# A change to a kernel

A Trainium2 kernel in raw Bass. Each change is traced through the code before it is run; then its result is given, and at the end why.

## The inputs

From the reference program:

~~~python
kernel_name = 'mk_xattn_ffn_d1_seqx_r8_7d802f'
~~~

The reference program's inputs, by name, type and shape:

~~~text
x: float32 [8, 56, 128]
ctx_768: float32 [8, 1500, 96]
L0_xattn_Wq: float32 [128, 512]
L0_xattn_Wk: float32 [96, 512]
L0_xattn_Wv: float32 [96, 512]
L0_xattn_Wout: float32 [512, 128]
L0_xattn_bout: float32 [128]
L0_ffn_clip_x: float32 [1]
L0_ffn_clip_down: float32 [1]
L0_ffn_w_gate: float32 [352, 128]
L0_ffn_w_up: float32 [352, 128]
L0_ffn_w_down: float32 [128, 352]
~~~

## The kernel

This version passes the check below. Parts that the changes do not touch are left out, as marked.

~~~python
import concourse.bass as bass
from concourse import mybir
from contextlib import ExitStack
F32 = mybir.dt.float32
F32R = mybir.dt.float32r
BF16 = mybir.dt.bfloat16
I8 = mybir.dt.int8
ACT = mybir.ActivationFunctionType
ALU = mybir.AluOpType
AX = mybir.AxisListType
B, S, D = 8, 56, 128
M, C = 1500, 96
H, DH = 8, 64
F = 352
KT = 125
T = M // KT
HQ = H * S
G = 4
GQ = HQ // G
MC = 500
NM = M // MC
CHUNKS = G * NM
PAIRS = B // 2
TOK = 2 * S
ALLTOK = B * S
LAG = 3
NATIVE = (5, 11)
SPLIT = tuple(t for t in range(T) if t not in NATIVE)
NS, NN = len(SPLIT), len(NATIVE)
HALF_S = NS // 2
FIRST_CHUNK_PLAN = (0, 1, 1, 1, 1, 1, 1, 2, 2, 2)
FULL_HEADS = 3
HP = H // 2
RING = 4
SCALE = DH ** -0.5
EPS = 1e-5
QMAX = 127.0
HALVES = [slice(0, ALLTOK // 2), slice(ALLTOK // 2, ALLTOK)]
FT = [(0, 128), (128, 128), (256, 96)]
def chunks_at(b, t):
    if t >= T - 2:
        return [(b + 2, t - (T - 2))] if b + 2 < B else []
    if b + 1 >= B:
        return []
    if b == 0:
        return [(1, c) for c in range(sum(FIRST_CHUNK_PLAN[:t]), sum(FIRST_CHUNK_PLAN[:t + 1]))]
    return [(b + 1, t + 2)]
def splits_before(n):
    return NS * (n // T) + sum(t < n % T for t in SPLIT)
def program(nc, x_d, ctxT_d, ctx_d, wqT_d, wkT_d, wvT_d, wout_d, misc_d, wg_d, wu_d, wd_d, out_d):
    stack = ExitStack()
    with stack:
        def sb(name, shape, dt=F32):
            return stack.enter_context(nc.sbuf_tensor(name, shape, dt))
        def ps(name, cols=512, dt=F32):
            return stack.enter_context(nc.psum_tensor(name, [128, cols], dt))
        def sem(name):
            return stack.enter_context(nc.semaphore(name))
        ident = sb("ident", [128, 128])
# ... lines 60 to 63 left out
        wvo = sb("wvo", [C, 2, HP, D])
        misc = sb("misc", [128, D + 2])
        sig127 = sb("sig127", [128, 2])
        ident_sig = [sb(f"ident_sig{k}", [128, 128]) for k in range(2)]
        x_in = sb("x_in", [TOK, PAIRS, D])
        xb = sb("xb", [TOK, PAIRS, D])
# ... lines 70 to 74 left out
        minus_half = sb("minus_half", [TOK, PAIRS])
# ... lines 76 to 78 left out
        x1 = sb("x1", [TOK, PAIRS, D])
        xh = sb("xh", [TOK, PAIRS, D])
        stats2, mv2 = sb("stats2", [TOK, 6]), sb("mv2", [TOK, 2])
        veps2, rstd2, nt2 = sb("veps2", [TOK, 1]), sb("rstd2", [TOK, 1]), sb("nt2", [TOK, 1])
        q_hi = sb("q_hi", [C + 1, B, HQ], F32R)
        q_lo = sb("q_lo", [C, B, HQ], F32R)
        ctxT_in = [sb(f"ctxT_in{p}", [C, M]) for p in range(2)]
        ctxT_hi = [sb(f"ctxT_hi{p}", [C + 1, M], F32R) for p in range(3)]
# ... lines 87 to 97 left out
        inv_t = sb("inv_t", [C, HQ // 32])
        inv = sb("inv", [C, HQ])
        attn = sb("attn", [C, H, 2, S])
        wg, wu = sb("wg", [128, 3, D]), sb("wu", [128, 3, D])
        wd = sb("wd", [D, F])
        wg_q, wu_q = sb("wg_q", [128, 3, D], BF16), sb("wu_q", [128, 3, D], BF16)
        wd_q = sb("wd_q", [D, F], BF16)
# ... lines 105 to 108 left out
        wscale, winv = sb("wscale", [128, 7]), sb("winv", [128, 7])
        xmax = sb("xmax", [TOK, PAIRS])
        xmax1 = sb("xmax1", [TOK, 1])
        xs = sb("xs", [128, 3])
        xscale = sb("xscale", [128, 6])
# ... lines 114 to 128 left out
        p_n = ps("p_n", NM * 512)
        p_s = [p_sw[:, 512 * i:512 * i + 512] for i in range(2)]
        p_mb = [p_m[:, 512 * i:512 * i + 512] for i in range(NM)]
        p_nb = [p_n[:, 512 * i:512 * i + 512] for i in range(NM)]
        p_o, p_x = p_nb[0:2], p_nb[2]
# ... lines 134 to 141 left out
        xh_banks = [p_o[0], p_s[1]]
        y_banks = [p_o[0], p_o[1]]
        names = """
            x0_loaded x_loaded vo_loaded misc_loaded ffn_loaded filler_made warm_made ident_made consts_made ones_made
            ln_step ln0_step pow_made xn_made xnT_made xnT_copied wqk_made wqk_copied wvo_made wvo_copied clip_exp clip_step
            first_q_made first_q_hi_made first_q_full_made ctxT0_hi_made ctxT0_rest_made ctxT1_hi_made first_ctxT_lo_made first_ctx_hi_made
            first_q_lo_made first_chunk_made first_max_made xn0_made shift_made xb_made q_made q_hi_made q_full_made q_lo_made last_q_lo_made row_made ctxT_hi_made ctxT_lo_made ctx_hi_made ctx_lo_made
            max_scored chunk_max_made max_made scored exp_made lo_made pv_done norm_step attn_made last_attn_made
            projected x1_made x1_kept ln2_step veps2_made pow2_made x_centred xh_made
            w_step w_quantised sig_spread wT_made wT_copied
            xhT_made x1T_made x1T_copied xmax3_step xmax_step xmax_spread xscale_made x8_made x_quantised
            gate_made up_made up2_made silu_made h_made last_h_made h_step hmax_ready hmax_spread hs_made
# ... lines 154 to 164 left out
        def key_piece(k):
            return slice(k * MC, (k + 1) * MC)
        def wait_ctxT_hi(eng, b, k):
            if b == 0 and k == 0:
                eng.wait_ge(s.ctxT0_hi_made, 1)
            elif b == 0:
                eng.wait_ge(s.ctxT0_rest_made, k)
            elif b == 1:
                eng.wait_ge(s.ctxT1_hi_made, k + 1)
            else:
                eng.wait_ge(s.ctxT_hi_made, NM * (b - 2) + k + 1)
        def wait_ctxT_lo(eng, b):
            if b == 0:
                eng.wait_ge(s.first_ctxT_lo_made, NM)
            else:
                eng.wait_ge(s.ctxT_lo_made, NM * b)
        def wait_ctxT_in(eng, b):
            if b % 2:
                eng.wait_ge(ctxT_loaded[1], 16 * (b // 2 + 1))
            else:
                eng.wait_ge(ctxT_loaded[0], 16 * (b // 2))
        @block.sync
        def _(sp):
            def load_ctxT(b):
                sp.dma_start(ctxT_in[b % 2][:, :], ctxT_d[b, :, :]).then_inc(ctxT_loaded[b % 2], 16)
            def load_ctx(b):
                sp.dma_start(ctx_in[b % 2][:, :, :].rearrange("k t c -> k (t c)"), ctx_d[b, :, 0:NS * C])\
                    .then_inc(ctx_loaded[b % 2], 16)
            def load_nat(b):
                sp.dma_start(ctx_nat[b % 2][:, :, 0:C],
                             ctx_d[b, :, NS * C:T * C].rearrange("k (t c) -> k t c", c=C)).then_inc(nat_loaded[b % 2], 16)
            def move_max(b, g):
                sp.wait_ge(s.max_made, G * (b - 1) + g + 1)
                sp.dma_start(q_hi[C:C + 1, b, g * GQ:(g + 1) * GQ].bitcast(F32),
                             maxima[b % 2][:, g:g + 1]).then_inc(max_moved[b % 2], 16)
# ... lines 200 to 240 left out
        def _(pool):
# ... lines 242 to 280 left out
            for n in range(T * B):
# ... lines 282 to 305 left out
                if n == T + 11:
                    pool.tensor_copy(ident16[:, :], ident[:, :]).then_inc(s.ident_made, 1)
                    pool.wait_ge(s.ident_made, 3)
                if b % 2 and b >= 3 and t == 1:
                    pool.wait_ge(s.veps2_made, (b - 1) // 2)
                    pool.tensor_tensor(rstd2[:, :], veps2[:, :], minus_half[:, 0:1], ALU.pow)\
                        .then_inc(s.pow2_made, 1)
            pool.wait_ge(s.veps2_made, PAIRS)
            pool.tensor_tensor(rstd2[:, :], veps2[:, :], minus_half[:, 0:1], ALU.pow).then_inc(s.pow2_made, 1)
            pool.wait_ge(s.silu_made, 3)
            pool.wait_ge(s.up2_made, 1)
# ... lines 317 to 319 left out
        def _(act):
# ... lines 321 to 324 left out
            for k in range(2):
# ... lines 326 to 329 left out
                if k == 0:
                    act.wait_ge(s.xnT_made, 1)
                    act.activation(xnT[:, 0:TOK], p_mb[2][:, 0:TOK], ACT.Copy, scale=-0.5).then_inc(s.xnT_copied, 1)
            for g in range(2):
                act.wait_ge(s.first_q_made, g + 1)
                act.activation(q_hi[0:C, 0, g * GQ:(g + 1) * GQ], first_q[g], ACT.Copy).then_inc(s.first_q_hi_made, 1)
            act.wait_ge(s.first_q_made, G)
            act.activation(q_hi[0:C, 0, 2 * GQ:HQ], p_x[0:C, 0:2 * GQ], ACT.Copy).then_inc(s.first_q_hi_made, 2)
            act.activation(e_full[0:C, 0, 2 * GQ:HQ], p_x[0:C, 0:2 * GQ], ACT.Copy).then_inc(s.first_q_full_made, 1)
            for g in range(2):
# ... lines 340 to 347 left out
            def row_copy(k, cols):
                act.wait_ge(s.row_made, k + 1)
                act.activation(q_hi[C:C + 1, 0, cols], row_banks[3 * k][C:C + 1, cols], ACT.Copy)\
                    .then_inc(max_moved[0], 8 * G)
            def split_q(h):
                q_psum = q_banks[h][0:C, S:ALLTOK]
                act.wait_ge(s.q_made, h + 1)
                act.activation(q_hi[0:C, 1:B, h * S:(h + 1) * S], q_psum.rearrange("p (b i) -> p b i", i=S), ACT.Copy)\
                    .then_inc(s.q_hi_made, 1)
                if h < FULL_HEADS:
                    act.activation(q_full[h], q_psum, ACT.Copy).then_inc(s.q_full_made, 1)
            def ctxT1_hi(k):
                if k == 0:
                    wait_ctxT_in(act, 1)
                act.activation(ctxT_hi[1][0:C, key_piece(k)], ctxT_in[1][:, key_piece(k)], ACT.Copy)\
                    .then_inc(s.ctxT1_hi_made, 1)
# ... lines 364 to 370 left out
            def split_ctxT_hi(b, k):
                if k == 0:
                    wait_ctxT_in(act, b)
                    if b >= 3:
                        act.wait_ge(s.scored, T * (b - 2))
                act.activation(ctxT_hi[b % 3][0:C, key_piece(k)], ctxT_in[b % 2][:, key_piece(k)], ACT.Copy)\
                    .then_inc(s.ctxT_hi_made, 1)
            def split_ctx_hi(b, k):
                if k == 0:
                    act.wait_ge(ctx_loaded[b % 2], 16 * (b // 2 + 1))
                    if b >= 2:
                        act.wait_ge(s.pv_done, T * (b - 1))
                tiles = slice(k * HALF_S, (k + 1) * HALF_S)
                act.activation(ctx_hi[b % 2][:, tiles, 0:C], ctx_in[b % 2][:, tiles, :], ACT.Copy)\
                    .then_inc(s.ctx_hi_made, 1)
            for n in range(T * B):
# ... lines 387 to 395 left out
                if b == 1 and t == 2:
                    act.wait_ge(s.misc_loaded, 16)
                    act.activation(sig127[:, :], misc[:, D:D + 2], ACT.Exp, scale=-1.0).then_inc(s.clip_exp, 1)
                act.wait_ge(s.scored, n + 1)
                if n >= RING:
# ... lines 401 to 418 left out
            for k in range(2):
                act.activation(ident_sig[k][:, :], ident[:, :], ACT.Copy, scale=sig127[:, k:k + 1])\
                    .then_inc(s.sig_spread, 1)
            for k, dst in enumerate((wgT[:, :], wuT[:, :], wdT[:, :, :])):
                src = p_mb[k].bitcast(BF16)
                act.wait_ge(s.wT_made, k + 1)
                if k < 2:
                    act.activation(dst, src[:, 0:F], ACT.Copy).then_inc(s.wT_copied, 1)
                else:
                    act.activation(dst[:, 0:2, :], src[:, 0:2 * D].rearrange("p (f n) -> p f n", n=D), ACT.Copy)
                    act.activation(dst[0:96, 2, :], src[0:96, 2 * D:3 * D], ACT.Copy).then_inc(s.wT_copied, 1)
            act.activation(warm[:, :], sig127[0:1, :], ACT.Silu)
            act.wait_ge(s.x1T_made, 1)
            act.activation(x1T[:, :], p_s[0][:, 0:ALLTOK], ACT.Copy).then_inc(s.x1T_copied, 1)
            act.wait_ge(s.xmax_step, 6)
            others = HALVES[1]
            act.activation(x8[:, others], xh_banks[1][:, others], ACT.Copy, scale=xs[:, 2:3]).then_inc(s.x8_made, 1)
            act.wait_ge(s.xscale_made, 1)
            for k, cols in enumerate(HALVES):
                act.wait_ge(s.gate_made, k + 1)
# ... lines 439 to 446 left out
            act.wait_ge(s.gate_made, 4)
            act.activation(silu[:, 1, :], g_banks[1][:, 0:ALLTOK], ACT.Silu, scale=xscale[:, 1:2]).then_inc(s.silu_made, 1)
            act.wait_ge(s.h_made, 4)
            act.wait_ge(s.hs_made, 1)
            act.activation(h8[:, 1, :], hh[:, 1, 0:ALLTOK], ACT.Copy, scale=hs[:, 2:3]).then_inc(s.h8_made, 1)
            act.wait_ge(s.h8_made, 1)
            act.activation(hq[:, 1, :], h8[:, 1, :], ACT.Copy).then_inc(s.h1_quantised, 1)
            act.wait_ge(s.y_step, 3)
            act.dma_start(out_d[:, HALVES[1]], y[:, HALVES[1]]).then_inc(s.out_stored, 16)
        @block.vector
        def _(dve):
# ... lines 458 to 491 left out
            def first_chunk(k):
                dve.wait_ge(s.max_scored, k + 1)
                dve.reduce_max(chunk_max[:, 0, k:k + 1], p_mb[k][0:GQ, 0:MC], AX.X).then_inc(s.first_chunk_made, 1)
# ... lines 495 to 503 left out
            def first_max(g):
                dve.wait_ge(s.max_scored, NM * (g + 1))
                banks = (p_m, p_n)[g % 2][0:GQ, :].rearrange("p (k c) -> p k c", k=NM)
                dve.reduce_max(maxima[0][:, g:g + 1], banks[:, :, 0:MC], AX.XY).then_inc(s.first_max_made, 1)
            def split_q_lo(h):
                dve.wait_ge(s.q_hi_made, h + 1)
                heads_q = slice(h * S, (h + 1) * S)
                dve.tensor_tensor(q_lo[:, 1:B, heads_q],
                                  q_banks[h][0:C, S:ALLTOK].rearrange("p (b i) -> p b i", i=S),
                                  q_hi[0:C, 1:B, heads_q], ALU.subtract).then_inc(s.last_q_lo_made, 1)
            def split_ctxT_lo(b, k):
                wait_ctxT_hi(dve, b, k)
                if k == 0 and b >= 2:
                    dve.wait_ge(s.scored, T * (b - 1))
                dve.tensor_tensor(ctxT_lo[b % 2][:, key_piece(k)], ctxT_in[b % 2][:, key_piece(k)],
                                  ctxT_hi[b % 3][0:C, key_piece(k)], ALU.subtract).then_inc(s.ctxT_lo_made, 1)
            def split_ctx_lo(b, k):
                if b == 0:
                    dve.wait_ge(s.first_ctx_hi_made, 1)
                else:
                    dve.wait_ge(s.ctx_hi_made, 2 * (b - 1) + k + 1)
                if k == 0 and b >= 2:
                    dve.wait_ge(s.pv_done, T * (b - 1))
                tiles = slice(k * HALF_S, (k + 1) * HALF_S)
                dve.tensor_tensor(ctx_lo[b % 2][:, tiles, :], ctx_in[b % 2][:, tiles, :], ctx_hi[b % 2][:, tiles, 0:C],
                                  ALU.subtract).then_inc(s.ctx_lo_made, 1)
            def chunk(b, c):
                dve.wait_ge(s.max_scored, CHUNKS * b + c + 1)
                dve.reduce_max(chunk_max[:, c // NM, c % NM:c % NM + 1], p_mb[c % NM][0:GQ, 0:MC], AX.X)\
                    .then_inc(s.chunk_max_made, 1)
            def group(b, g):
                dve.wait_ge(s.chunk_max_made, CHUNKS * (b - 1) + NM * g + NM)
                dve.reduce_max(maxima[b % 2][:, g:g + 1], chunk_max[:, g, :], AX.X).then_inc(s.max_made, 1)
            for g in range(1, G):
                first_max(g)
            def normalise(b, par, step):
                done = 5 * b
                if step == 0:
                    dve.wait_ge(s.pv_done, T * b + T)
                    dve.transpose(den_t[:, :], p_o[par][C:128, 0:HQ]).then_inc(s.norm_step, 1)
                elif step == 1:
                    dve.wait_ge(s.norm_step, done + 1)
# ... lines 546 to 551 left out
                        .then_inc(s.norm_step, 1)
                else:
                    dve.wait_ge(s.norm_step, done + 5)
                    dve.tensor_tensor(attn[:, :, par, :], p_o[par][0:C, 0:HQ].rearrange("p (h i) -> p h i", i=S),
                                      inv[:, :].rearrange("p (h i) -> p h i", i=S), ALU.mult)\
                        .then_inc(s.attn_made, 1)
            def normalise_last():
                step = norm_half
                n_blocks = HQ // 64
                halves = [(k, slice(k * (HQ // 2), (k + 1) * (HQ // 2)), slice(k * n_blocks, (k + 1) * n_blocks),
                           slice(k * (H // 2), (k + 1) * (H // 2))) for k in range(2)]
                def columns(k, cols, blocks, heads):
                    dve.transpose(den_t[:, cols], p_o[1][C:128, cols]).then_inc(step[k], 1)
                def invert():
                    for k in range(2):
                        dve.wait_ge(step[k], 1)
                    for r in range(0, C, 32):
                        dve.reciprocal(inv_t[r:r + 32, :], den_t[:, :].rearrange("p (k j) -> p k j", j=32)[:, :, 0])\
                            .then_inc(step[0], 1)
                def rows(k, cols, blocks, heads):
                    dve.wait_ge(step[0], 4)
                    dve.transpose(inv[:, cols], inv_t[:, blocks].unsqueeze(2).to_broadcast([C, n_blocks, 32]))\
                        .then_inc(step[k], 1)
                def scale(k, cols, blocks, heads):
                    dve.wait_ge(step[k], 5 - 3 * k)
                    dve.tensor_tensor(attn[:, heads, 1, :], p_o[1][0:C, cols].rearrange("p (h i) -> p h i", i=S),
                                      inv[:, cols].rearrange("p (h i) -> p h i", i=S), ALU.mult)\
                        .then_inc(s.last_attn_made, 1)
                dve.wait_ge(s.pv_done, T * B)
                columns(*halves[0])
                columns(*halves[1])
                invert()
                for half in halves:
                    rows(*half)
                    scale(*half)
            def residual(p, step):
                if step == 0:
                    dve.wait_ge(s.projected, p + 1)
                    if p == 0:
                        dve.wait_ge(s.xb_made, 1)
                    dve.tensor_tensor(x1_now[:, :], p_x[0:TOK, 0:D],
                                      xb[:, p, :], ALU.add)\
                        .then_inc(s.x1_made, 1)
                elif step == 1:
                    dve.wait_ge(s.x1_made, p + 1)
                    dve.bn_stats(stats2[:, :], x1_now[:, :]).then_inc(s.ln2_step, 1)
                elif step == 2:
                    dve.wait_ge(s.ln2_step, 4 * p + 1)
                    dve.tensor_scalar(x1[:, p, :], x1_now[:, :], 1.0, None, ALU.mult).then_inc(s.x1_kept, 1)
                    dve.bn_aggr(mv2[:, :], stats2[:, :]).then_inc(s.ln2_step, 1)
                else:
                    dve.wait_ge(s.ln2_step, 4 * p + 2)
                    dve.tensor_scalar(veps2[:, :], mv2[:, 1:2], EPS, None, ALU.add).then_inc(s.veps2_made, 1)
            def layernorm2(p):
                dve.tensor_scalar(x1_now[:, :], x1_now[:, :], mv2[:, 0:1], None, ALU.subtract)\
                    .then_inc(s.x_centred, 1)
                dve.wait_ge(s.pow2_made, p + 1)
                newton_one(dve, rstd2[:, :], nt2[:, :], veps2[:, :], s.ln2_step, 4 * p + 2)
                dve.wait_ge(s.x_centred, p + 1)
                dve.tensor_scalar(xh[:, p, :], x1_now[:, :], rstd2[:, :], -0.5, ALU.mult, ALU.mult).then_inc(s.xh_made, 1)
            def quantise_weights():
                dve.wait_ge(s.ffn_loaded, 80)
                for k, w in ((0, wg), (3, wu)):
                    dve.reduce_max(wmax[:, k:k + 2], w[:, 0:2, :], AX.X, apply_absolute_value=True)
                    dve.reduce_max(wmax[0:96, k + 2:k + 3], w[0:96, 2, :], AX.X, apply_absolute_value=True)
                dve.reduce_max(wmax[:, 6:7], wd[:, :], AX.X, apply_absolute_value=True).then_inc(s.w_step, 1)
                dve.wait_ge(s.w_step, 2)
                dve.tensor_scalar(wscale[:, :], wmax[:, :], 1.0 / QMAX, None, ALU.mult).then_inc(s.w_step, 1)
                dve.wait_ge(s.w_step, 3)
                dve.reciprocal(winv[:, :], wscale[:, :]).then_inc(s.w_step, 1)
                dve.wait_ge(s.w_step, 4)
                jobs = [(w[0:fn, f, :], q[0:fn, f, :], winv[0:fn, k + f:k + f + 1], slice((k + f) * D, (k + f + 1) * D))
                        for k, w, q in ((0, wg, wg_q), (3, wu, wu_q)) for f, (_, fn) in enumerate(FT)]
                jobs += [(wd[:, :], wd_q[:, :], winv[:, 6:7], slice(6 * D, 6 * D + F))]
                for w, q, r, cols in jobs:
                    dve.tensor_scalar(w8[0:w.shape[0], cols], w, r, None, ALU.mult).then_inc(s.w_step, 1)
                for n, (w, q, r, cols) in enumerate(jobs):
                    dve.wait_ge(s.w_step, 5 + n)
                    dve.tensor_copy(q, w8[0:w.shape[0], cols]).then_inc(s.w_quantised, 1)
            for b in range(B):
# ... lines 632 to 635 left out
                for t in range(T):
# ... lines 637 to 663 left out
                        split_ctx_lo(1, 0)
                    if b == 1 and t == 0:
                        split_ctx_lo(1, 1)
                    if b % 2 == 0 and b and t >= T - 3:
                        for step in ((0,), (1,), (2, 3))[t - (T - 3)]:
                            residual((b - 2) // 2, step)
                    if b % 2 and b >= 3 and t == 9:
                        layernorm2((b - 3) // 2)
                if b == B - 1:
                    quantise_weights()
            dve.reduce_max(xmax[:, 0:3], xh[:, 0:3, :], AX.X, apply_absolute_value=True).then_inc(s.xmax3_step, 1)
            dve.wait_ge(s.xmax3_step, 1)
            dve.reduce_max(xmax[:, 2:3], xmax[:, 0:3], AX.X).then_inc(s.xmax_step, 1)
            normalise_last()
            dve.wait_ge(s.projected, PAIRS)
            dve.bn_stats(stats2[:, :], p_x[0:TOK, 0:D]).then_inc(s.ln2_step, 1)
            dve.wait_ge(s.ln2_step, 4 * PAIRS - 3)
            dve.bn_aggr(mv2[:, :], stats2[:, :]).then_inc(s.ln2_step, 1)
            dve.wait_ge(s.ln2_step, 4 * PAIRS - 2)
            dve.tensor_scalar(veps2[:, :], mv2[:, 1:2], EPS, None, ALU.add).then_inc(s.veps2_made, 1)
            dve.tensor_scalar(x1_now[:, :], p_x[0:TOK, 0:D], mv2[:, 0:1], None, ALU.subtract).then_inc(s.xmax_step, 1)
            dve.wait_ge(s.xmax_step, 2)
            dve.reduce_max(xmax1[:, :], x1_now[:, :], AX.X, apply_absolute_value=True).then_inc(s.xmax_step, 1)
            dve.wait_ge(s.pow2_made, PAIRS)
            newton_one(dve, rstd2[:, :], nt2[:, :], veps2[:, :], s.ln2_step, 4 * (PAIRS - 1) + 2)
            dve.tensor_scalar(xmax[:, 3:4], xmax1[:, :], rstd2[:, :], -0.5, ALU.mult, ALU.mult).then_inc(s.xmax_step, 1)
            dve.tensor_scalar(xh[:, PAIRS - 1, :], x1_now[:, :], rstd2[:, :], -0.5, ALU.mult, ALU.mult)\
                .then_inc(s.xh_made, 1)
            dve.tensor_copy(x1[:, PAIRS - 1, :], p_x[0:TOK, 0:D]).then_inc(s.x1_kept, 1)
            dve.wait_ge(s.xmax_spread, 1)
            dve.reduce_max(xs[:, 1:2], p_mb[0][:, 0:2 * TOK], AX.X).then_inc(s.xmax_step, 1)
            dve.wait_ge(s.xmax_step, 5)
            dve.reciprocal(xs[:, 2:3], xs[:, 1:2]).then_inc(s.xmax_step, 1)
            dve.tensor_scalar(xscale[:, :], wscale[:, 0:6], xs[:, 1:2], None, ALU.mult).then_inc(s.xscale_made, 1)
            own, others = HALVES
            dve.wait_ge(s.xmax_step, 6)
            dve.wait_ge(s.xhT_made, 1)
            dve.tensor_scalar(x8[:, own], xh_banks[0][:, own], xs[:, 2:3], None, ALU.mult).then_inc(s.xmax_step, 1)
            dve.wait_ge(s.xmax_step, 7)
            dve.tensor_copy(xq[:, own], x8[:, own]).then_inc(s.x_quantised, 1)
            dve.wait_ge(s.x8_made, 1)
            dve.tensor_copy(xq[:, others], x8[:, others]).then_inc(s.x_quantised, 1)
            def multiply(f, cols, n_silu, n_up):
                fn = FT[f][1]
                dve.wait_ge(s.up_made, n_up)
                dve.wait_ge(s.silu_made, n_silu)
                dve.scalar_tensor_tensor(hh[0:fn, f, cols], u_banks[f][0:fn, cols], xscale[0:fn, 3 + f:4 + f],
                                         silu[0:fn, f, cols], ALU.mult, ALU.mult).then_inc(s.h_made, 1)
            def largest(k, f):
                fn = FT[f][1]
                dve.reduce_max(hh[0:fn, 1, ALLTOK + k:ALLTOK + k + 1], hh[0:fn, f, 0:ALLTOK], AX.X,
                               apply_absolute_value=True).then_inc(s.h_step, 1)
            multiply(0, own, 1, 1)
            multiply(0, others, 2, 1)
# ... lines 718 to 725 left out
            dve.wait_ge(s.h_step, 2)
            dve.reduce_max(hmax1[:, :], hh[:, 1, :], AX.X, apply_absolute_value=True).then_inc(s.hmax_ready, 1)
            dve.wait_ge(s.hmax_spread, 1)
            dve.reduce_max(hs[:, 1:2], p_o[0][:, 0:128], AX.X).then_inc(s.h_step, 1)
# ... lines 730 to 746 left out
        def _(pe):
            def busy(n, bank):
                for _ in range(n):
                    pe.matmul(bank[:, :], filler[:, :].to_broadcast([128, 128]),
                              filler[:, :].to_broadcast([128, 512]), start=True, stop=True)
# ... lines 752 to 783 left out
            def max_chunk(b, c):
                g, k = c // NM, c % NM
                if g == 0:
                    wait_ctxT_hi(pe, b, k)
                if b == 1 and k == 0:
                    pe.wait_ge(s.q_hi_made, 2 * g + 2)
                if b == 1 and c < 2:
                    pe.wait_ge(s.last_q_lo_made, c + 2)
                done = CHUNKS * (b - 1) + c - NM + 1
                if done > 0:
                    pe.wait_ge(s.chunk_max_made, done)
                pe.matmul(p_mb[k][0:GQ, 0:MC], q_hi[0:C, b, g * GQ:(g + 1) * GQ],
                          ctxT_hi[b % 3][0:C, key_piece(k)], start=True, stop=True).then_inc(s.max_scored, 1)
            def scores(n):
                b, t = divmod(n, T)
                if t == 0:
                    wait_ctxT_lo(pe, b)
                    if b == 0:
                        pe.wait_ge(s.first_q_lo_made, 1)
                        pe.wait_ge(s.q_full_made, FULL_HEADS)
                if n == 1:
                    pe.wait_ge(s.last_q_lo_made, 1)
                if n >= 2:
                    pe.wait_ge(s.exp_made, 2 * (n - 1))
                keys = slice(t * KT, (t + 1) * KT)
                o = p_s[n % 2][0:KT, 0:HQ]
                pe.matmul(o, ctxT_lo[b % 2][:, keys], q_hi[0:C, b, :], start=True, stop=False)
                pe.matmul(o, ctxT_hi[b % 3][0:C, keys], q_lo[:, b, :], start=False, stop=False)
                if t == 0:
                    pe.wait_ge(max_moved[b % 2], 16 * G * (b // 2 + 1))
                pe.matmul(o, ctxT_hi[b % 3][:, keys], q_hi[:, b, :], start=False, stop=True).then_inc(s.scored, 1)
            def weighted(n):
                b, t = divmod(n, T)
                k, o = n % RING, p_o[b % 2]
                if t == 0:
                    if b == 1:
                        pe.wait_ge(s.last_q_lo_made, H - FULL_HEADS)
                    elif b >= 2:
                        pe.wait_ge(s.attn_made, b - 1)
                    if b == 2:
                        pe.wait_ge(s.wvo_copied, 2)
                if t in NATIVE:
                    j = NATIVE.index(t)
                    if j == 0:
                        pe.wait_ge(nat_loaded[b % 2], 16 * (b // 2 + 1))
                    pe.wait_ge(s.exp_made, 2 * n + 2)
                    pe.matmul(o[:, 0:HQ], ctx_nat[b % 2][:, j, :], e_full[:, k, :], start=(t == 0), stop=(t == T - 1),
                              skip_group_check=True).then_inc(s.pv_done, 1)
                    return
                j = SPLIT.index(t)
                if j % HALF_S == 0:
                    pe.wait_ge(s.ctx_lo_made, 2 * b + j // HALF_S + 1)
                pe.wait_ge(s.exp_made, 2 * n + 1)
                pe.matmul(o[:, 0:HQ], ctx_hi[b % 2][:, j, :], e_hi[:, k, :], start=(t == 0), stop=False,
                          skip_group_check=True)
                pe.matmul(o[0:C, 0:HQ], ctx_lo[b % 2][:, j, :], e_hi[:, k, :], start=False, stop=False,
                          skip_group_check=True)
                pe.wait_ge(s.lo_made, splits_before(n) + 1)
                pe.matmul(o[:, 0:HQ], ctx_hi[b % 2][:, j, :], e_lo[:, k, :], start=False, stop=(t == T - 1),
                          skip_group_check=True).then_inc(s.pv_done, 1)
            def project(p):
                pe.wait_ge(s.attn_made, 2 * p + 2)
                for h in range(H):
                    last = pe.matmul(p_x[0:TOK, 0:D], attn[:, h, :, :].rearrange("c b i -> c (b i)"), wvo[:, h % 2, h // 2, :],
                                     start=(h == 0), stop=(h == H - 1))
                last.then_inc(s.projected, 1)
            def project_last(p):
                pe.wait_ge(s.x1_made, p)
                pe.matmul(p_x[0:TOK, 0:D], ident[0:TOK, 0:TOK], xb[:, p, :], start=True, stop=False)
                for h in range(H):
                    pe.wait_ge(s.last_attn_made, 1 + h // 4)
                    last = pe.matmul(p_x[0:TOK, 0:D], attn[:, h, :, :].rearrange("c b i -> c (b i)"), wvo[:, h % 2, h // 2, :],
                                     start=False, stop=(h == H - 1))
                last.then_inc(s.projected, 1)
            def weights_vo():
                pe.wait_ge(s.vo_loaded, 32)
                pe.wait_ge(s.attn_made, 1)
                for j in range(HP):
                    for k, bank in enumerate((p_o[0], p_x)):
                        rows = slice(k * DH, (k + 1) * DH)
                        last = pe.matmul(bank[0:C, j * D:(j + 1) * D], wvT[rows, j, :], wout[rows, j, :],
                                         start=True, stop=True)
                last.then_inc(s.wvo_made, 1)
            def transpose_weights(k):
                o = p_mb[k].bitcast(BF16)
                for f, (f0, fn) in enumerate(FT):
                    if k < 2:
                        last = pe.transpose(o[:, f0:f0 + fn], (wg_q, wu_q)[k][0:fn, f, :], ident16[0:fn, 0:fn])
                    else:
                        last = pe.transpose(o[0:fn, f * D:(f + 1) * D], wd_q[:, f0:f0 + fn], ident16[:, :])
                last.then_inc(s.wT_made, 1)
            def query(h):
                if h < 2:
                    pe.wait_ge(s.first_q_full_made, 3)
                    pe.wait_ge(s.xnT_copied, 2)
                elif h < 4:
                    pe.wait_ge(s.q_full_made, h - 1)
                elif h < 6:
                    pe.wait_ge(s.first_max_made, G - 1)
                else:
                    pe.wait_ge(s.first_max_made, G)
                pe.matmul(q_banks[h][0:C, S:ALLTOK], wqk[:, h % 2, h // 2, :], xnT[:, S:ALLTOK], start=True, stop=True)\
                    .then_inc(s.q_made, 1)
            def row(g):
                return pe.matmul(row_banks[g][C:C + 1, g * GQ:(g + 1) * GQ], maxima[0][:, g:g + 1], ident[0:GQ, 0:GQ],
                                 start=True, stop=True)
# ... lines 890 to 909 left out
            for g in range(G - 1):
                if g == 0:
                    pe.wait_ge(s.first_max_made, G - 1)
                last = row(g)
            last.then_inc(s.row_made, 1)
            query(4)
            pe.wait_ge(s.ones_made, 3)
            pe.wait_ge(s.first_max_made, G)
            row(G - 1).then_inc(s.row_made, 1)
            for n in range(T * B):
# ... lines 920 to 926 left out
                scores(n)
                for nb, c in chunks_at(b, t):
                    max_chunk(nb, c)
                if b % 2 == 0 and b and t == 8:
                    project((b - 2) // 2)
                if b == 0 and t < 3:
                    query(5 + t)
# ... lines 934 to 936 left out
                    weighted(n - LAG)
            for n in range(T * B - LAG, T * B):
                weighted(n)
            pe.wait_ge(s.w_quantised, 7)
            for k in range(3):
                transpose_weights(k)
            pe.wait_ge(s.xh_made, PAIRS - 1)
            pe.wait_ge(s.x1_kept, PAIRS - 1)
            for p in range(PAIRS - 1):
                pe.transpose(xh_banks[p // 2][:, p * TOK:(p + 1) * TOK], xh[:, p, :], ident[0:TOK, 0:TOK])
                pe.transpose(p_s[0][:, p * TOK:(p + 1) * TOK], x1[:, p, :], ident[0:TOK, 0:TOK])
            pe.wait_ge(s.wT_copied, 3)
            pe.wait_ge(s.xmax_step, 1)
            pe.wait_ge(s.sig_spread, 2)
            pe.matmul(p_mb[0][:, 0:TOK], xmax[:, 2:3].to_broadcast([TOK, 128]), ident_sig[0][0:TOK, 0:TOK],
                      start=True, stop=True)
            busy(3, p_mb[1])
            project_last(PAIRS - 1)
            busy(10, p_mb[1])
            pe.wait_ge(s.xmax_step, 4)
            pe.matmul(p_mb[0][:, TOK:2 * TOK], xmax[:, 3:4].to_broadcast([TOK, 128]), ident_sig[0][0:TOK, 0:TOK],
                      start=True, stop=True).then_inc(s.xmax_spread, 1)
            pe.wait_ge(s.xh_made, PAIRS)
            pe.transpose(xh_banks[1][:, (PAIRS - 1) * TOK:PAIRS * TOK], xh[:, PAIRS - 1, :], ident[0:TOK, 0:TOK])\
                .then_inc(s.xhT_made, 1)
            pe.wait_ge(s.x1_kept, PAIRS)
            pe.transpose(p_s[0][:, (PAIRS - 1) * TOK:PAIRS * TOK], x1[:, PAIRS - 1, :], ident[0:TOK, 0:TOK])\
                .then_inc(s.x1T_made, 1)
            busy(6, p_mb[1])
            pe.wait_ge(s.x1T_copied, 1)
            def gate(f):
                f0, fn = FT[f]
                pe.matmul(g_banks[f][0:fn, 0:ALLTOK], wgT[:, f0:f0 + fn], xq[:, :], start=True, stop=True)\
                    .then_inc(s.gate_made, 1)
            def up(f):
                f0, fn = FT[f]
                pe.matmul(u_banks[f][0:fn, 0:ALLTOK], wuT[:, f0:f0 + fn], xq[:, :], start=True, stop=True)\
                    .then_inc(s.up_made, 1)
            for k, cols in enumerate(HALVES):
                pe.wait_ge(s.x_quantised, k + 1)
                pe.matmul(g0_banks[k][:, cols], wgT[:, 0:128], xq[:, cols], start=True, stop=True).then_inc(s.gate_made, 1)
            up(0)
            gate(2)
            for k in (1, 0):
                last = pe.matmul(u2_banks[k][0:96, HALVES[k]], wuT[:, 256:F], xq[:, HALVES[k]], start=True, stop=True)
            last.then_inc(s.up_made, 1)
            gate(1)
            up(1)
# ... lines 985 to 1000 left out
def newton(dve, r, t, v, step, n):
    dve.tensor_tensor(t, r, r, ALU.mult).then_inc(step, 1)
    dve.wait_ge(step, n + 1)
    dve.tensor_tensor(t, t, v, ALU.mult).then_inc(step, 1)
    dve.wait_ge(step, n + 2)
    dve.scalar_tensor_tensor(r, t, 3.0, r, ALU.subtract, ALU.mult).then_inc(step, 1)
    dve.wait_ge(step, n + 3)
def newton_one(dve, r, t, v, step, n):
    dve.scalar_tensor_tensor(t, r, r, v, ALU.mult, ALU.mult).then_inc(step, 1)
    dve.wait_ge(step, n + 1)
    dve.scalar_tensor_tensor(r, t, 3.0, r, ALU.subtract, ALU.mult).then_inc(step, 1)
    dve.wait_ge(step, n + 2)
def kernel(x, ctx_768, L0_xattn_Wq, L0_xattn_Wk, L0_xattn_Wv, L0_xattn_Wout, L0_xattn_bout,
# ... lines 1014 to 1034 left out
    args = [nc.dram_tensor(k, v.shape, mybir.dt.from_np(v.dtype), kind="ExternalInput").ap() for k, v in arrays.items()]
    out = nc.dram_tensor("out_d", (D, ALLTOK), F32, kind="ExternalOutput").ap()
# ... lines 1037 to 1041 left out
~~~

## The check

Each version is built for the chip and then run in the instruction-level simulator with its race detector on. The run must end, and the outputs must be finite and agree with the reference within bounds. A version can fail by a data race, a semaphore race, a deadlock, NaN or inf, wrong values, a read of memory that it has not written, or a refusal by the build. The simulator fills memory that was never written with NaN and refuses most reads of bytes that still belong to an earlier tile.

## Change 1, to the kernel above

~~~diff
--- before.py
+++ after.py
@@ -80,6 +80,9 @@
         xh = sb("xh", [TOK, PAIRS, D])
         stats2, mv2 = sb("stats2", [TOK, 6]), sb("mv2", [TOK, 2])
         veps2, rstd2, nt2 = sb("veps2", [TOK, 1]), sb("rstd2", [TOK, 1]), sb("nt2", [TOK, 1])
+        late_stats, late_mv = sb("late_stats", [TOK, 6]), sb("late_mv", [TOK, 2])
+        late_veps, late_rstd, late_nt = sb("late_veps", [TOK, 1]), sb("late_rstd", [TOK, 1]), sb("late_nt", [TOK, 1])
+        late_x, late_max = sb("late_x", [TOK, D]), sb("late_max", [TOK, 1])
         q_hi = sb("q_hi", [C + 1, B, HQ], F32R)
         q_lo = sb("q_lo", [C, B, HQ], F32R)
         ctxT_in = [sb(f"ctxT_in{p}", [C, M]) for p in range(2)]
@@ -98,6 +101,7 @@
         inv_t = sb("inv_t", [C, HQ // 32])
         inv = sb("inv", [C, HQ])
         attn = sb("attn", [C, H, 2, S])
+        attn_late = sb("attn_late", [C, H, 2, S])
         wg, wu = sb("wg", [128, 3, D]), sb("wu", [128, 3, D])
         wd = sb("wd", [D, F])
         wg_q, wu_q = sb("wg_q", [128, 3, D], BF16), sb("wu_q", [128, 3, D], BF16)
@@ -147,7 +151,7 @@
             first_q_made first_q_hi_made first_q_full_made ctxT0_hi_made ctxT0_rest_made ctxT1_hi_made first_ctxT_lo_made first_ctx_hi_made
             first_q_lo_made first_chunk_made first_max_made xn0_made shift_made xb_made q_made q_hi_made q_full_made q_lo_made last_q_lo_made row_made ctxT_hi_made ctxT_lo_made ctx_hi_made ctx_lo_made
             max_scored chunk_max_made max_made scored exp_made lo_made pv_done norm_step attn_made last_attn_made
-            projected x1_made x1_kept ln2_step veps2_made pow2_made x_centred xh_made
+            projected x1_made x1_kept ln2_step veps2_made pow2_made x_centred xh_made late_projected late_kept late_step late_veps_made late_pow late_xh_made
             w_step w_quantised sig_spread wT_made wT_copied
             xhT_made x1T_made x1T_copied xmax3_step xmax_step xmax_spread xscale_made x8_made x_quantised
             gate_made up_made up2_made silu_made h_made last_h_made h_step hmax_ready hmax_spread hs_made
@@ -306,11 +310,21 @@
                 if n == T + 11:
                     pool.tensor_copy(ident16[:, :], ident[:, :]).then_inc(s.ident_made, 1)
                     pool.wait_ge(s.ident_made, 3)
-                if b % 2 and b >= 3 and t == 1:
+                if b in (3, 5) and t == 1:
                     pool.wait_ge(s.veps2_made, (b - 1) // 2)
                     pool.tensor_tensor(rstd2[:, :], veps2[:, :], minus_half[:, 0:1], ALU.pow)\
                         .then_inc(s.pow2_made, 1)
-            pool.wait_ge(s.veps2_made, PAIRS)
+            pool.wait_ge(s.late_veps_made, 1)
+            pool.tensor_tensor(late_rstd[:, :], late_veps[:, :], minus_half[:, 0:1], ALU.pow).then_inc(s.late_pow, 1)
+            pool.wait_ge(s.late_pow, 1)
+            pool.tensor_tensor(late_nt[:, :], late_rstd[:, :], late_rstd[:, :], ALU.mult).then_inc(s.late_pow, 1)
+            pool.wait_ge(s.late_pow, 2)
+            pool.tensor_scalar(late_nt[:, :], late_nt[:, :], late_veps[:, :], 3.0, ALU.mult, ALU.subtract)\
+                .then_inc(s.late_pow, 1)
+            pool.wait_ge(s.late_pow, 3)
+            pool.tensor_tensor(late_rstd[:, :], late_nt[:, :], late_rstd[:, :], ALU.mult).then_inc(s.late_pow, 1)
+            pool.wait_ge(s.late_pow, 4)
+            pool.wait_ge(s.veps2_made, PAIRS - 1)
             pool.tensor_tensor(rstd2[:, :], veps2[:, :], minus_half[:, 0:1], ALU.pow).then_inc(s.pow2_made, 1)
             pool.wait_ge(s.silu_made, 3)
             pool.wait_ge(s.up2_made, 1)
@@ -419,6 +433,8 @@
             for k in range(2):
                 act.activation(ident_sig[k][:, :], ident[:, :], ACT.Copy, scale=sig127[:, k:k + 1])\
                     .then_inc(s.sig_spread, 1)
+            act.wait_ge(s.late_projected, 1)
+            act.activation(x1[:, PAIRS - 2, :], p_o[0][0:TOK, 0:D], ACT.Copy).then_inc(s.late_kept, 1)
             for k, dst in enumerate((wgT[:, :], wuT[:, :], wdT[:, :, :])):
                 src = p_mb[k].bitcast(BF16)
                 act.wait_ge(s.wT_made, k + 1)
@@ -428,9 +444,12 @@
                     act.activation(dst[:, 0:2, :], src[:, 0:2 * D].rearrange("p (f n) -> p f n", n=D), ACT.Copy)
                     act.activation(dst[0:96, 2, :], src[0:96, 2 * D:3 * D], ACT.Copy).then_inc(s.wT_copied, 1)
             act.activation(warm[:, :], sig127[0:1, :], ACT.Silu)
+            act.wait_ge(s.late_step, 3)
+            act.wait_ge(s.late_pow, 4)
+            act.activation(xh[:, PAIRS - 2, :], late_x[:, :], ACT.Copy, scale=late_rstd[:, :]).then_inc(s.late_xh_made, 1)
             act.wait_ge(s.x1T_made, 1)
             act.activation(x1T[:, :], p_s[0][:, 0:ALLTOK], ACT.Copy).then_inc(s.x1T_copied, 1)
-            act.wait_ge(s.xmax_step, 6)
+            act.wait_ge(s.xmax_step, 7)
             others = HALVES[1]
             act.activation(x8[:, others], xh_banks[1][:, others], ACT.Copy, scale=xs[:, 2:3]).then_inc(s.x8_made, 1)
             act.wait_ge(s.xscale_made, 1)
@@ -552,7 +571,8 @@
                         .then_inc(s.norm_step, 1)
                 else:
                     dve.wait_ge(s.norm_step, done + 5)
-                    dve.tensor_tensor(attn[:, :, par, :], p_o[par][0:C, 0:HQ].rearrange("p (h i) -> p h i", i=S),
+                    pair = attn_late if b in (4, 5) else attn
+                    dve.tensor_tensor(pair[:, :, par, :], p_o[par][0:C, 0:HQ].rearrange("p (h i) -> p h i", i=S),
                                       inv[:, :].rearrange("p (h i) -> p h i", i=S), ALU.mult)\
                         .then_inc(s.attn_made, 1)
             def normalise_last():
@@ -572,18 +592,23 @@
                     dve.wait_ge(step[0], 4)
                     dve.transpose(inv[:, cols], inv_t[:, blocks].unsqueeze(2).to_broadcast([C, n_blocks, 32]))\
                         .then_inc(step[k], 1)
-                def scale(k, cols, blocks, heads):
-                    dve.wait_ge(step[k], 5 - 3 * k)
-                    dve.tensor_tensor(attn[:, heads, 1, :], p_o[1][0:C, cols].rearrange("p (h i) -> p h i", i=S),
+                def scale(first, n_heads):
+                    cols = slice(first * S, (first + n_heads) * S)
+                    dve.tensor_tensor(attn[:, first:first + n_heads, 1, :],
+                                      p_o[1][0:C, cols].rearrange("p (h i) -> p h i", i=S),
                                       inv[:, cols].rearrange("p (h i) -> p h i", i=S), ALU.mult)\
                         .then_inc(s.last_attn_made, 1)
                 dve.wait_ge(s.pv_done, T * B)
                 columns(*halves[0])
                 columns(*halves[1])
                 invert()
-                for half in halves:
-                    rows(*half)
-                    scale(*half)
+                rows(*halves[0])
+                dve.wait_ge(step[0], 5)
+                scale(0, 2)
+                scale(2, 2)
+                rows(*halves[1])
+                dve.wait_ge(step[1], 2)
+                scale(4, 4)
             def residual(p, step):
                 if step == 0:
                     dve.wait_ge(s.projected, p + 1)
@@ -664,43 +689,65 @@
                         split_ctx_lo(1, 0)
                     if b == 1 and t == 0:
                         split_ctx_lo(1, 1)
-                    if b % 2 == 0 and b and t >= T - 3:
+                    if b in (2, 4) and t >= T - 3:
                         for step in ((0,), (1,), (2, 3))[t - (T - 3)]:
                             residual((b - 2) // 2, step)
-                    if b % 2 and b >= 3 and t == 9:
+                    if b in (3, 5) and t == 9:
                         layernorm2((b - 3) // 2)
                 if b == B - 1:
                     quantise_weights()
-            dve.reduce_max(xmax[:, 0:3], xh[:, 0:3, :], AX.X, apply_absolute_value=True).then_inc(s.xmax3_step, 1)
+            dve.reduce_max(xmax[:, 0:2], xh[:, 0:2, :], AX.X, apply_absolute_value=True).then_inc(s.xmax3_step, 1)
             dve.wait_ge(s.xmax3_step, 1)
-            dve.reduce_max(xmax[:, 2:3], xmax[:, 0:3], AX.X).then_inc(s.xmax_step, 1)
+            dve.reduce_max(xmax[:, 2:3], xmax[:, 0:2], AX.X).then_inc(s.xmax_step, 1)
             normalise_last()
-            dve.wait_ge(s.projected, PAIRS)
+            late = PAIRS - 2
+            dve.wait_ge(s.late_kept, 1)
+            dve.bn_stats(late_stats[:, :], x1[:, late, :]).then_inc(s.late_step, 1)
+            dve.wait_ge(s.late_step, 1)
+            dve.bn_aggr(late_mv[:, :], late_stats[:, :]).then_inc(s.late_step, 1)
+            dve.wait_ge(s.late_step, 2)
+            dve.tensor_scalar(late_veps[:, :], late_mv[:, 1:2], EPS, None, ALU.add).then_inc(s.late_veps_made, 1)
+            dve.tensor_scalar(late_x[:, :], x1[:, late, :], late_mv[:, 0:1], -0.5, ALU.subtract, ALU.mult)\
+                .then_inc(s.late_step, 1)
+            dve.wait_ge(s.late_step, 3)
+            dve.reduce_max(late_max[:, :], late_x[:, :], AX.X, apply_absolute_value=True).then_inc(s.late_step, 1)
+            dve.wait_ge(s.late_step, 4)
+            dve.tensor_scalar(late_max[:, :], late_max[:, :], -1.0, None, ALU.mult).then_inc(s.late_step, 1)
+            dve.wait_ge(s.projected, PAIRS - 1)
             dve.bn_stats(stats2[:, :], p_x[0:TOK, 0:D]).then_inc(s.ln2_step, 1)
-            dve.wait_ge(s.ln2_step, 4 * PAIRS - 3)
+            dve.wait_ge(s.ln2_step, 4 * PAIRS - 7)
             dve.bn_aggr(mv2[:, :], stats2[:, :]).then_inc(s.ln2_step, 1)
-            dve.wait_ge(s.ln2_step, 4 * PAIRS - 2)
+            dve.wait_ge(s.ln2_step, 4 * PAIRS - 6)
             dve.tensor_scalar(veps2[:, :], mv2[:, 1:2], EPS, None, ALU.add).then_inc(s.veps2_made, 1)
             dve.tensor_scalar(x1_now[:, :], p_x[0:TOK, 0:D], mv2[:, 0:1], None, ALU.subtract).then_inc(s.xmax_step, 1)
             dve.wait_ge(s.xmax_step, 2)
             dve.reduce_max(xmax1[:, :], x1_now[:, :], AX.X, apply_absolute_value=True).then_inc(s.xmax_step, 1)
-            dve.wait_ge(s.pow2_made, PAIRS)
-            newton_one(dve, rstd2[:, :], nt2[:, :], veps2[:, :], s.ln2_step, 4 * (PAIRS - 1) + 2)
-            dve.tensor_scalar(xmax[:, 3:4], xmax1[:, :], rstd2[:, :], -0.5, ALU.mult, ALU.mult).then_inc(s.xmax_step, 1)
+            dve.wait_ge(s.xmax_step, 3)
+            dve.tensor_scalar(xmax1[:, :], xmax1[:, :], -0.5, None, ALU.mult).then_inc(s.xmax_step, 1)
+            dve.wait_ge(s.late_pow, 4)
+            dve.wait_ge(s.late_step, 5)
+            dve.scalar_tensor_tensor(xmax[:, 2:3], late_max[:, :], late_rstd[:, :], xmax[:, 2:3], ALU.mult, ALU.max)\
+                .then_inc(s.late_step, 1)
+            dve.wait_ge(s.pow2_made, PAIRS - 1)
+            newton_one(dve, rstd2[:, :], nt2[:, :], veps2[:, :], s.ln2_step, 4 * (PAIRS - 2) + 2)
+            dve.wait_ge(s.xmax_step, 4)
+            dve.wait_ge(s.late_step, 6)
+            dve.scalar_tensor_tensor(xmax[:, 3:4], xmax1[:, :], rstd2[:, :], xmax[:, 2:3], ALU.mult, ALU.max)\
+                .then_inc(s.xmax_step, 1)
             dve.tensor_scalar(xh[:, PAIRS - 1, :], x1_now[:, :], rstd2[:, :], -0.5, ALU.mult, ALU.mult)\
                 .then_inc(s.xh_made, 1)
             dve.tensor_copy(x1[:, PAIRS - 1, :], p_x[0:TOK, 0:D]).then_inc(s.x1_kept, 1)
             dve.wait_ge(s.xmax_spread, 1)
-            dve.reduce_max(xs[:, 1:2], p_mb[0][:, 0:2 * TOK], AX.X).then_inc(s.xmax_step, 1)
-            dve.wait_ge(s.xmax_step, 5)
+            dve.reduce_max(xs[:, 1:2], p_mb[0][:, 0:TOK], AX.X).then_inc(s.xmax_step, 1)
+            dve.wait_ge(s.xmax_step, 6)
             dve.reciprocal(xs[:, 2:3], xs[:, 1:2]).then_inc(s.xmax_step, 1)
-            dve.tensor_scalar(xscale[:, :], wscale[:, 0:6], xs[:, 1:2], None, ALU.mult).then_inc(s.xscale_made, 1)
             own, others = HALVES
-            dve.wait_ge(s.xmax_step, 6)
+            dve.wait_ge(s.xmax_step, 7)
             dve.wait_ge(s.xhT_made, 1)
             dve.tensor_scalar(x8[:, own], xh_banks[0][:, own], xs[:, 2:3], None, ALU.mult).then_inc(s.xmax_step, 1)
-            dve.wait_ge(s.xmax_step, 7)
+            dve.wait_ge(s.xmax_step, 8)
             dve.tensor_copy(xq[:, own], x8[:, own]).then_inc(s.x_quantised, 1)
+            dve.tensor_scalar(xscale[:, :], wscale[:, 0:6], xs[:, 1:2], None, ALU.mult).then_inc(s.xscale_made, 1)
             dve.wait_ge(s.x8_made, 1)
             dve.tensor_copy(xq[:, others], x8[:, others]).then_inc(s.x_quantised, 1)
             def multiply(f, cols, n_silu, n_up):
@@ -847,11 +894,18 @@
                     last = pe.matmul(p_x[0:TOK, 0:D], attn[:, h, :, :].rearrange("c b i -> c (b i)"), wvo[:, h % 2, h // 2, :],
                                      start=(h == 0), stop=(h == H - 1))
                 last.then_inc(s.projected, 1)
+            def project_late(p):
+                pe.wait_ge(s.attn_made, B - 1)
+                pe.matmul(p_o[0][0:TOK, 0:D], ident[0:TOK, 0:TOK], xb[:, p, :], start=True, stop=False)
+                for h in range(H):
+                    last = pe.matmul(p_o[0][0:TOK, 0:D], attn_late[:, h, :, :].rearrange("c b i -> c (b i)"),
+                                     wvo[:, h % 2, h // 2, :], start=False, stop=(h == H - 1))
+                last.then_inc(s.late_projected, 1)
             def project_last(p):
-                pe.wait_ge(s.x1_made, p)
+                pe.wait_ge(s.x1_made, PAIRS - 2)
                 pe.matmul(p_x[0:TOK, 0:D], ident[0:TOK, 0:TOK], xb[:, p, :], start=True, stop=False)
                 for h in range(H):
-                    pe.wait_ge(s.last_attn_made, 1 + h // 4)
+                    pe.wait_ge(s.last_attn_made, min(1 + h // 2, 3))
                     last = pe.matmul(p_x[0:TOK, 0:D], attn[:, h, :, :].rearrange("c b i -> c (b i)"), wvo[:, h % 2, h // 2, :],
                                      start=False, stop=(h == H - 1))
                 last.then_inc(s.projected, 1)
@@ -927,7 +981,7 @@
                 scores(n)
                 for nb, c in chunks_at(b, t):
                     max_chunk(nb, c)
-                if b % 2 == 0 and b and t == 8:
+                if b in (2, 4) and t == 8:
                     project((b - 2) // 2)
                 if b == 0 and t < 3:
                     query(5 + t)
@@ -937,29 +991,35 @@
                     weighted(n - LAG)
             for n in range(T * B - LAG, T * B):
                 weighted(n)
+            project_late(PAIRS - 2)
             pe.wait_ge(s.w_quantised, 7)
             for k in range(3):
                 transpose_weights(k)
-            pe.wait_ge(s.xh_made, PAIRS - 1)
-            pe.wait_ge(s.x1_kept, PAIRS - 1)
-            for p in range(PAIRS - 1):
+            pe.wait_ge(s.xh_made, PAIRS - 2)
+            pe.wait_ge(s.x1_kept, PAIRS - 2)
+            pe.wait_ge(s.late_kept, 1)
+            for p in range(PAIRS - 2):
                 pe.transpose(xh_banks[p // 2][:, p * TOK:(p + 1) * TOK], xh[:, p, :], ident[0:TOK, 0:TOK])
                 pe.transpose(p_s[0][:, p * TOK:(p + 1) * TOK], x1[:, p, :], ident[0:TOK, 0:TOK])
             pe.wait_ge(s.wT_copied, 3)
-            pe.wait_ge(s.xmax_step, 1)
             pe.wait_ge(s.sig_spread, 2)
-            pe.matmul(p_mb[0][:, 0:TOK], xmax[:, 2:3].to_broadcast([TOK, 128]), ident_sig[0][0:TOK, 0:TOK],
-                      start=True, stop=True)
+            busy(1, p_mb[1])
             busy(3, p_mb[1])
             project_last(PAIRS - 1)
-            busy(10, p_mb[1])
-            pe.wait_ge(s.xmax_step, 4)
-            pe.matmul(p_mb[0][:, TOK:2 * TOK], xmax[:, 3:4].to_broadcast([TOK, 128]), ident_sig[0][0:TOK, 0:TOK],
+            busy(4, p_mb[1])
+            p = PAIRS - 2
+            pe.wait_ge(s.late_kept, 1)
+            pe.transpose(p_s[0][:, p * TOK:(p + 1) * TOK], x1[:, p, :], ident[0:TOK, 0:TOK])
+            pe.wait_ge(s.late_xh_made, 1)
+            pe.transpose(xh_banks[1][:, p * TOK:(p + 1) * TOK], xh[:, p, :], ident[0:TOK, 0:TOK])
+            busy(2, p_mb[1])
+            pe.wait_ge(s.xmax_step, 5)
+            pe.matmul(p_mb[0][:, 0:TOK], xmax[:, 3:4].to_broadcast([TOK, 128]), ident_sig[0][0:TOK, 0:TOK],
                       start=True, stop=True).then_inc(s.xmax_spread, 1)
-            pe.wait_ge(s.xh_made, PAIRS)
+            pe.wait_ge(s.xh_made, PAIRS - 1)
             pe.transpose(xh_banks[1][:, (PAIRS - 1) * TOK:PAIRS * TOK], xh[:, PAIRS - 1, :], ident[0:TOK, 0:TOK])\
                 .then_inc(s.xhT_made, 1)
-            pe.wait_ge(s.x1_kept, PAIRS)
+            pe.wait_ge(s.x1_kept, PAIRS - 1)
             pe.transpose(p_s[0][:, (PAIRS - 1) * TOK:PAIRS * TOK], x1[:, PAIRS - 1, :], ident[0:TOK, 0:TOK])\
                 .then_inc(s.x1T_made, 1)
             busy(6, p_mb[1])
~~~

### Trace

1. Hunks, in order.
   - Allocations: `late_stats`, `late_mv`, `late_veps`, `late_rstd`, `late_nt`, `late_x`, `late_max`, `attn_late`; six semaphores `late_*`.
   - Pool: the in-loop pow runs only for b = 3, 5; a `late_rstd` chain is added; the final `veps2_made` wait is `PAIRS - 1`.
   - ACT: copies `p_o[0]` to `x1[:, 2, :]`, makes `xh[:, 2, :]`, and waits `xmax_step` 7.
   - DVE: `attn_late` for b = 4, 5; `scale` in three pieces; residual/layernorm2 for pairs 0 and 1 only; late statistics; renumbered `ln2_step` and `xmax_step`; `xscale` moved.
   - PE: `project_late` into `p_o[0]`; project at b = 2, 4; one spread matmul into `p_mb[0]` in place of two; transposes of pair 2 moved.

2. Space. `attn_late` is 8·2·56·4 = 3584 bytes a partition and `late_x` 512; the small ones add tens of bytes. Growth is near 4 KiB. The total cannot be formed, because many allocations are left out, but the printed large ones (`q_hi`, `q_lo` 14336 each, `ctxT_in` 12000, `ctxT_hi` 18000) leave wide room under the roughly 208 KiB usable that the Trainium skill's SBUF page states.

3. Who fills `attn_late` before `project_late` reads it? `pair = attn_late if b in (4, 5) else attn` writes par 0 at b = 4 and par 1 at b = 5, all heads. PE waits `attn_made` at B − 1 = 7. `normalise` runs for b = 0..6, one increment each, so 7 needs all of them. Batch 6 goes to `attn` par 0 and batch 7 to par 1 through `normalise_last`. Overwriting `attn` at b = 6 needs project(1) finished, and residual(1) waited `projected` 2 on DVE in batch 4.

4. Is `p_o[0]` free for `project_late`? Batch 6 accumulates there, and its last reader is the DVE multiply that increments `attn_made` to 7. Batch 7 uses `p_o[1]`, as does `normalise_last`, in another bank. The first matmul has `start=True` over partitions 0..111, then eight accumulate. `xb` is ready because residual(0) waited `xb_made` on DVE before that seventh increment. ACT waits `late_projected`, then reads; PE waits `late_kept` before transposing xh pairs 0 and 1 into `p_o[0]`. Write, read and rewrite are ordered.

5. Could the new ACT wait stop the queue? PE reaches `project_late` after `weighted(95)`, which needs only earlier exps, and batch 6's normalise precedes it on DVE. ACT then copies the three weight transposes, which PE issues next. PE's later `wT_copied` 3 is met. DVE made `w_quantised` before `normalise_last`. No cycle there.

6. Old counters by hand.
   - `projected`: pairs 0 and 1 give 2, `project_last` 3; the wait is 3.
   - `x1_made`: 2; the wait is `PAIRS - 2` = 2.
   - `ln2_step`: four per pair gives 8; bn_stats 9 (wait 9), bn_aggr 10 (wait 10); `newton_one` with n = 10 waits 11 and 12.
   - `veps2_made`: waits 1 and 2 at b = 3 and 5, then 3.
   - `pow2_made`: 3, and the wait is 3.
   - `xh_made`, `x1_kept`: 2 before the first transposes, 3 at the end; waits 2 and 3.

7. `xmax_step`: reduce of columns 0:2 gives 1, `x1_now` 2, `xmax1` 3, its scaling 4, `xmax[:, 3:4]` 5 (PE waits 5), `xs[:, 1:2]` 6, reciprocal 7 (ACT and DVE wait 7), `x8` 8 (wait 8). All have one incrementing engine, DVE.

8. `late_step`: bn_stats 1, bn_aggr 2, `late_x` 3, reduce 4, negation 5, max 6; each dependent read waits its value. ACT waits 3 for `late_x`. `late_pow` runs 1 to 4 on Pool with a wait after each. Does the DVE engine alone order these? The Trainium skill says DRAIN does not make a same-engine read-after-write safe, and here every such read, `late_mv` included (wait 2), has its own wait.

9. Signs. Pool makes nt = r²v − 3, then r·nt ≈ −2r. `late_x` is (x − mean)·(−0.5), so the product is (x − mean)·r, as wanted. `late_max` is max|late_x| times −1; times −2r it is positive, max|xh|. `xmax1`·(−0.5)·rstd2 is positive likewise. The two `scalar_tensor_tensor` calls with `ALU.max` fold pairs 0, 1, then 2, then 3 into `xmax[:, 3:4]`. The second reads `xmax[:, 2:3]` after `late_step` 6 and `rstd2` after `ln2_step` 12. Column 2 was first written under `xmax_step` 1, which the wait for 3 covers.

10. Does the single spread suffice? `xs` reduces `p_mb[0][:, 0:TOK]`, which the sole matmul fills from column 3 through `ident_sig[0]`. `wT_copied` 3 freed `p_mb[0]`, `sig_spread` 2 made the identity, and `xmax_spread` precedes the DVE read. Columns TOK:2·TOK are no longer read.

11. `normalise_last`: `step[0]` is 1, then three reciprocals give 4; `rows` of half 0 gives 5, waited before heads 0–3. `step[1]` goes 1 to 2, waited before heads 4–7. `last_attn_made` reaches 3; PE waits 1, 1, 2, 2, 3, 3, 3, 3, matching the pieces 0–1, 2–3, 4–7.

12. Pair 2's transposes: `x1` goes into `p_s[0]` columns 224:336 after `late_kept`, `xh` into `p_s[1]` at the same columns after `late_xh_made`. That needs DVE `late_step` 3 and Pool `late_pow` 4, neither of which waits on later PE work. Scores had been consumed: `weighted(95)` waited `exp_made` 192. ACT reads both banks only after `x1T_made`; the skill's TensorE page states that matmuls complete in program order, so that increment covers the earlier transposes. DVE reads `p_o[0]` after `xhT_made`.

13. `xscale` moved after `xq` own. Its readers: ACT waits `xscale_made`; DVE `multiply` waits `silu_made`, which follows that ACT wait. DVE issues it before waiting `x8_made`, so ACT's `x8` copy cannot hold it up.

14. Operands. Pool's added operands are all SBUF, so its lack of PSUM access does not matter. `late_rstd` as ACT's scale is [112, 1]. Pool writes `rstd2` again only after `veps2_made` 3, after DVE's last use. Parts of `normalise` and the tail are left out; the printed lines give them no changed count.

15. Weighing. The riskiest new access is `project_late` reusing `p_o[0]`, closed by `attn_made` 7 before it and `late_kept` after it. Every renumbered count matches its increments, the signs cancel, and no cycle was found. The forecast is that this version passes.

Verdict before the run: it passes the check (chance of passing: 88 in 100).

### Result

The version passed the check. It also gave the right result on a Trainium2 chip.

## Why change 1 passed

A near version failed with a data race:

~~~text
PsumBankConflict: PSUM bank conflict (core 0): Activation READ(p_n) and the earlier PE WRITE(p_n) both use PSUM bank 5, partitions 0-31, and nothing orders them: the earlier instruction is PE instruction #728 and engine Activation is only synchronized with PE instructions through #725.
Prior Instruction I-2750 :  PE Matmult out=[dt.float32@p_n_set+112:[[1536, 128], [1, 112]]] in=[dt.float32@ident_set:[[128, 112], [1, 112]], dt.float32@xh_set+128:[[512, 112], [1, 128]]] start_tensor_calc=True stop_tensor_calc=True is_transpose=True tile_size=(128, 128) tile_position=(0, 0) 
[cut]
~~~

From that version to this one:

~~~diff
--- before.py
+++ after.py
@@ -434,4 +434,6 @@
                 act.activation(ident_sig[k][:, :], ident[:, :], ACT.Copy, scale=sig127[:, k:k + 1])\
                     .then_inc(s.sig_spread, 1)
+            act.wait_ge(s.late_projected, 1)
+            act.activation(x1[:, PAIRS - 2, :], p_o[0][0:TOK, 0:D], ACT.Copy).then_inc(s.late_kept, 1)
             for k, dst in enumerate((wgT[:, :], wuT[:, :], wdT[:, :, :])):
                 src = p_mb[k].bitcast(BF16)
@@ -442,6 +444,4 @@
                     act.activation(dst[:, 0:2, :], src[:, 0:2 * D].rearrange("p (f n) -> p f n", n=D), ACT.Copy)
                     act.activation(dst[0:96, 2, :], src[0:96, 2 * D:3 * D], ACT.Copy).then_inc(s.wT_copied, 1)
-            act.wait_ge(s.late_projected, 1)
-            act.activation(x1[:, PAIRS - 2, :], p_o[0][0:TOK, 0:D], ACT.Copy).then_inc(s.late_kept, 1)
             act.activation(warm[:, :], sig127[0:1, :], ACT.Silu)
             act.wait_ge(s.late_step, 3)
@@ -998,4 +998,5 @@
             pe.wait_ge(s.xh_made, PAIRS - 2)
             pe.wait_ge(s.x1_kept, PAIRS - 2)
+            pe.wait_ge(s.late_kept, 1)
             for p in range(PAIRS - 2):
                 pe.transpose(xh_banks[p // 2][:, p * TOK:(p + 1) * TOK], xh[:, p, :], ident[0:TOK, 0:TOK])
~~~

The riskiest spot is bank reuse. `project_late` accumulates pair 2 in `p_o[0]`, ACT copies that bank into `x1[:, PAIRS - 2, :]`, and PE then transposes `xh` pairs 0 and 1 into it, since `xh_banks[0]` is `p_o[0]`. Before the projection, `attn_made` at 7 frees the bank; after it, PE's `pe.wait_ge(s.late_kept, 1)` holds the transposes until the copy is done.

The near version lacked that PE wait, and its ACT copy stood after the weight copies. The message pairs an ACT read with the transpose whose output starts at `p_n_set+112`, which is `p=1`. ACT was synchronised only through #725, likely the last weight transpose behind `wT_made` 3; 726 to 728 are then xh p0, x1 p0, xh p1. `late_projected` gives ACT only the start of the interval; `late_kept` supplies its end. Moving the copy earlier gives that signal before the weight copies; by itself it would not hold back these transposes, which PE issues before its `wT_copied` 3 wait, and that combination was not run.

The deciding rule comes from the message and agrees with the Trainium skill's PSUM page: two engines on one bank and quadrant need ordering, and the chip reports a collision instead of arbitrating. On a chip the near version could collide or overwrite the projection; that was not run.

The trace in hindsight. The forecast was right. Step 4 decided it: it named the ACT read of `p_o[0]` and closed the reuse with "PE waits `late_kept` before transposing xh pairs 0 and 1", the very line the near version lacked. Recounting gives `ln2_step` 8 then 9 to 12, `xmax_step` 1 to 8, `late_step` 1 to 6 and `exp_made` 192, all as written. Steps 3 to 5 rested partly on left-out loop lines, for normalise running on batches 0 to 6 and its place before the tail. Step 2's total could not be formed; the passing build settles that space.

To carry over. When a change parks a new result in a PSUM bank that a later matmul or transpose reuses, check both ends: the wait before the reader, and the writer's wait on the reader's completion.
